# Re-laying a grouped circulant convolution on all 128 partitions, with one taps load per group and the second diagonal block copied on the vector engine

A Trainium2 kernel in raw Bass, reviewed for correctness before it was run.

## The reference

~~~python
import numpy as np
import jax
import jax.numpy as jnp
def _softmax(x, axis=-1):
    return jax.nn.softmax(x, axis=axis)
def _gelu(x):
    return jax.nn.gelu(x, approximate=True)
def _silu(x):
    return jax.nn.silu(x)
def _sigmoid(x):
    return jax.nn.sigmoid(x)
def _layernorm(x, axis=-1, eps=1e-5):
    m = jnp.mean(x, axis=axis, keepdims=True)
    v = jnp.var(x, axis=axis, keepdims=True)
    return (x - m) / jnp.sqrt(v + eps)
def _scatter_add(tgt, idx, src, axis=0):
    return tgt.at[idx].add(src)
def _segment_sum(src, seg, n):
    return jax.ops.segment_sum(src, seg, n)
kernel_name = 'mk_conv_preact_d1_conv_nchw384_624409'
def setup_inputs(seed: int = 0):
    np.random.seed(seed)
    _w = jnp.asarray
    def _rec_inputs():
        import jax
        import jax.numpy as jnp
        _gk = jax.random.key(seed)
        x = -0.0001476 + 0.9999 * jax.random.normal(jax.random.fold_in(_gk, 1), (32, 384, 56, 56), jnp.float32)
        return x
    x = _rec_inputs()
    def _L0_conv_setup():
        import jax, jax.numpy as jnp
        import numpy as np
        B, C, H, W = (32, 384, 56, 56)
        key = jax.random.key(seed)
        k1, k2, k3 = jax.random.split(key, 3)
        x = jax.random.normal(k1, (B, C, H, W), dtype=jnp.float32)
        weight = jax.random.normal(k2, (C, 1, H, 1), dtype=jnp.float32) * 0.02
        bias = jax.random.normal(k3, (C,), dtype=jnp.float32)
        return {'x': x, 'weight': weight, 'bias': bias}
    _L0_conv_all = _L0_conv_setup()
    _L0_conv_in = {k: v for k, v in _L0_conv_all.items() if k in ('weight', 'bias', )}
    del _L0_conv_all
    return {
        "x": x,
        "L0_conv_weight": _L0_conv_in["weight"],
        "L0_conv_bias": _L0_conv_in["bias"],
    }
def reference(x, L0_conv_weight, L0_conv_bias):
    import jax
    import jax.numpy as jnp
    def _L0_conv_ref(x, weight, bias):
        import jax, jax.numpy as jnp
        import numpy as np
        B, C, H, W = (32, 384, 56, 56)
        x_cat = jnp.concatenate([x, x[:, :, :-1, :]], axis=2)
        out = jax.lax.conv_general_dilated(x_cat, weight, window_strides=(1, 1), padding='VALID', dimension_numbers=('NCHW', 'OIHW', 'NCHW'), feature_group_count=x.shape[1])
        return out + bias[None, :, None, None]
    def _gn(v, G=32, eps=1e-5):
        B_, C_, H_, W_ = v.shape
        g = v.reshape(B_, G, C_ // G, H_, W_)
        m = jnp.mean(g, axis=(2, 3, 4), keepdims=True)
        s = jnp.var(g, axis=(2, 3, 4), keepdims=True)
        return ((g - m) / jnp.sqrt(s + eps)).reshape(v.shape)
    def _ln_c(v, eps=1e-6):
        m = jnp.mean(v, axis=1, keepdims=True)
        s = jnp.var(v, axis=1, keepdims=True)
        return (v - m) / jnp.sqrt(s + eps)
    def _ln_t(v, eps=1e-5):
        m = jnp.mean(v, axis=-1, keepdims=True)
        s = jnp.var(v, axis=-1, keepdims=True)
        return (v - m) / jnp.sqrt(s + eps)
    def _to_tokens(v):
        B_, C_, H_, W_ = v.shape
        return v.reshape(B_, C_, H_ * W_).transpose(0, 2, 1)
    def _from_tokens(t, like):
        B_, C_, H_, W_ = like.shape
        return t.transpose(0, 2, 1).reshape(B_, C_, H_, W_)
    x = x + _L0_conv_ref(_gn(x), L0_conv_weight, L0_conv_bias)
    return x
_drawn_inputs = setup_inputs
def setup_inputs(seed=0):
    import zlib
    import numpy as np
    out = dict(_drawn_inputs(seed))
    spreads = {}
    factors = {}
    for name, (base, spread) in spreads.items():
        noise = np.random.default_rng([zlib.crc32(name.encode()), seed]).standard_normal(out[name].shape)
        drawn = base * np.exp(spread * noise) if base else spread * noise
        out[name] = jnp.asarray(drawn.astype(out[name].dtype))
    for name, factor in factors.items():
        out[name] = (out[name] * factor).astype(out[name].dtype)
    return out
~~~

## The kernel before

This version passed the check below.

~~~python
import itertools
from contextlib import ExitStack
import concourse.bass as bass
from concourse import mybir
ALU = mybir.AluOpType
ACT = mybir.ActivationFunctionType
AXIS = mybir.AxisListType
F32 = mybir.dt.float32
B, C, H, W = 32, 384, 56, 56
GROUPS = 32
CG = C // GROUPS
EPS = 1e-5
PAR = 2
P = PAR * H
ROWS = 128
BP = 8
HALVES = 2
CH = CG // HALVES
ROW = CH * W
FREE = BP * ROW
N = BP * W
UNITS = GROUPS * B // (PAR * BP)
PER_GROUP = UNITS // GROUPS
COUNT = CG * H * W
SUBS = HALVES * BP * 2
BLOCK = H * CG
TAPS = PAR * BLOCK
XS = 6
NS = 2
RS = 4
BANKS = 6
KEEP = 4
LEAD_STATS = 3
LEAD_COEF = 2
LEAD_NORM = 1
DVE_CH = (0, 2, 4, 6, 8, 10)
ACT_CH = (1, 3, 5, 7, 9, 11)
def through(channels, u, c):
    return u * len(channels) + sum(k <= c for k in channels)
def build(nc, x, taps, bias, out):
    with ExitStack() as ctx:
        def sb(name, shape):
            return ctx.enter_context(nc.sbuf_tensor(name, shape, F32))
        def psum(name, shape):
            return ctx.enter_context(nc.psum_tensor(name, shape, F32))
        def sem(name):
            return ctx.enter_context(nc.semaphore(name))
        xt = sb("xt", [ROWS, XS, HALVES, FREE])
        xn = sb("xn", [P, NS, HALVES, FREE])
        kept = sb("kept", [P, KEEP, N])
        runs = sb("runs", [P, 2, TAPS])
        bias_all = sb("bias_all", [P, C])
        neg_mean = sb("neg_mean", [P, P])
        avg = sb("avg", [P, P])
        avg_dev = sb("avg_dev", [P, P])
        eps = sb("eps", [P, 1])
        warm = sb("warm", [P, 1])
        three_halves = sb("three_halves", [P, BP])
        st = sb("st", [P, RS, HALVES, BP, 6])
        mpart = sb("mpart", [P, BP, 2])
        msum = sb("msum", [P, RS, BP])
        nmean = sb("nmean", [P, RS, BP])
        dev = sb("dev", [P, RS, SUBS])
        var = sb("var", [P, RS, BP])
        std = sb("std", [P, RS, BP])
        r0 = sb("r0", [P, RS, BP])
        hv = sb("hv", [P, BP])
        newt = sb("newt", [P, BP])
        rstd = sb("rstd", [P, RS, BP])
        shift = sb("shift", [P, RS, BP])
        conv = [psum(f"conv{p}", [P, 512]) for p in range(BANKS)]
        p_mean = psum("p_mean", [P, 512])
        p_var = psum("p_var", [P, 512])
        x_loaded = [[sem(f"x_loaded{s}_{h}") for h in range(HALVES)] for s in range(XS)]
        out_stored = [[sem(f"out_stored{s}_{h}") for h in range(HALVES)] for s in range(XS)]
        taps_loaded = [sem(f"taps_loaded{s}") for s in range(2)]
        bias_loaded = sem("bias_loaded")
        consts_set = sem("consts_set")
        runs_zeroed = sem("runs_zeroed")
        pool_link = sem("pool_link")
        stats_ready = sem("stats_ready")
        msum_ready = sem("msum_ready")
        mean_ready = sem("mean_ready")
        nmean_ready = sem("nmean_ready")
        dev_ready = sem("dev_ready")
        pvar_ready = sem("pvar_ready")
        var_ready = sem("var_ready")
        std_ready = sem("std_ready")
        r0_ready = sem("r0_ready")
        coef_ready = sem("coef_ready")
        norm_ready = sem("norm_ready")
        conv_ready = sem("conv_ready")
        dve_taken = sem("dve_taken")
        act_evicted = sem("act_evicted")
        pool_added = sem("pool_added")
        def channel_of(tile, slot, c):
            half = tile[0:P, slot, c // CH, :].rearrange("k (b c w) -> k b c w", b=BP, c=CH)
            return half[:, :, c % CH, :]
        def bias_of(u, c):
            k = u // PER_GROUP * CG + c
            return bias_all[:, k:k + 1]
        def kept_of(u, c):
            return kept[:, (through(ACT_CH, u, c) - 1) % KEEP, :].rearrange("k (b w) -> k b w", b=BP)
        def bank(c):
            return conv[c % BANKS][:, 0:N]
        def bank_bw(c):
            return bank(c).rearrange("k (b w) -> k b w", b=BP)
        block = ctx.enter_context(nc.Block())
        @block.sync
        def _(sp):
            def load(n, h):
                if n >= UNITS:
                    return
                if n >= XS:
                    sp.wait_ge(out_stored[n % XS][h], 16 * (n // XS))
                sp.dma_start(xt[:, n % XS, h, :], x[n, :, h, :]).then_inc(x_loaded[n % XS][h], 16)
            def load_taps(g):
                for par in range(PAR):
                    sp.dma_start(runs[par * H:(par + 1) * H, g % 2, par * BLOCK:(par + 1) * BLOCK], taps[g]
                                 ).then_inc(taps_loaded[g % 2], 16)
            def store(u, h):
                last = (h + 1) * CH - 1
                sp.wait_ge(dve_taken, through(DVE_CH, u, last))
                sp.wait_ge(pool_added, through(ACT_CH, u, last))
                sp.dma_start(out[u, :, h, :], xt[0:P, u % XS, h, :]).then_inc(out_stored[u % XS][h], 16)
            for h in range(HALVES):
                load(0, h)
            for h in range(HALVES):
                load(1, h)
            sp.wait_ge(runs_zeroed, 1)
            load_taps(0)
            sp.dma_start(bias_all[:], bias.broadcast_to([P, C])).then_inc(bias_loaded, 16)
            for n in range(2, XS):
                for h in range(HALVES):
                    load(n, h)
                if n == 3:
                    load_taps(1)
            for u in range(UNITS):
                for h in range(HALVES):
                    store(u, h)
                    g = u // PER_GROUP + 2
                    if h == 1 and u % PER_GROUP == PER_GROUP - 1 and g < GROUPS:
                        load_taps(g)
                    if u >= 1:
                        load(u - 1 + XS, h)
            for s in range(XS):
                for h in range(HALVES):
                    sp.wait_ge(out_stored[s][h], 16 * len(range(s, UNITS, XS)))
        @block.gpsimd
        def _(pool):
            link = itertools.count(1)
            def chained(ins):
                ins.then_inc(pool_link, 1)
                pool.wait_ge(pool_link, next(link))
            chained(nc.gpsimd.memset(neg_mean[:], -1.0 / (H * SUBS // BP)))
            chained(nc.gpsimd.memset(avg[:], 1.0 / COUNT))
            chained(nc.gpsimd.memset(avg_dev[:], 1.0 / (H * SUBS // BP)))
            for m in (neg_mean, avg, avg_dev):
                chained(nc.gpsimd.affine_select(out=m[:, 0:H], in_=m[:, 0:H], compare_op=ALU.is_ge, fill=0.0,
                                                base=H - 1, pattern=[[0, H]], channel_multiplier=-1))
                nc.gpsimd.affine_select(out=m[:, H:P], in_=m[:, H:P], compare_op=ALU.is_ge, fill=0.0,
                                        base=-H, pattern=[[0, H]], channel_multiplier=1).then_inc(consts_set, 1)
            nc.gpsimd.memset(three_halves[:], 1.5).then_inc(consts_set, 1)
            pool.wait_ge(consts_set, 5)
            def add_means(n):
                r = n % RS
                pool.wait_ge(stats_ready, n + 1)
                chained(nc.gpsimd.tensor_tensor(
                    mpart[:], st[:, r, 0, :, :].rearrange("k b (e f) -> k b e f", e=2)[:, :, :, 1],
                    st[:, r, 1, :, :].rearrange("k b (e f) -> k b e f", e=2)[:, :, :, 1], ALU.add))
                nc.gpsimd.tensor_tensor(msum[:, r, :], mpart[:, :, 0], mpart[:, :, 1], ALU.add
                                        ).then_inc(msum_ready, 1)
            def deviations(n):
                r = n % RS
                pool.wait_ge(nmean_ready, n + 1)
                d = dev[:, r, :].rearrange("k (h b e) -> k h b e", h=HALVES, b=BP)
                for h in range(HALVES):
                    means = st[:, r, h, :, :].rearrange("k b (e f) -> k b e f", e=2)[:, :, :, 1]
                    nm = nmean[:, r, :].rearrange("k (b o) -> k b o", o=1).broadcast_to([P, BP, 2])
                    ins = nc.gpsimd.tensor_tensor(d[:, h], means, nm, ALU.add)
                    ins.then_inc(pool_link, 1)
                    top = next(link)
                pool.wait_ge(pool_link, top)
                nc.gpsimd.tensor_tensor(dev[:, r, :], dev[:, r, :], dev[:, r, :], ALU.mult).then_inc(dev_ready, 1)
            def newton(n):
                r = n % RS
                pool.wait_ge(var_ready, n + 1)
                chained(nc.gpsimd.tensor_scalar(hv[:], var[:, r, :], EPS, -0.5, ALU.add, ALU.mult))
                pool.wait_ge(r0_ready, n + 1)
                chained(nc.gpsimd.tensor_tensor(newt[:], r0[:, r, :], r0[:, r, :], ALU.mult))
                chained(nc.gpsimd.tensor_tensor(newt[:], newt[:], hv[:], ALU.mult))
                chained(nc.gpsimd.tensor_tensor(newt[:], newt[:], three_halves[:], ALU.add))
                chained(nc.gpsimd.tensor_tensor(rstd[:, r, :], newt[:], r0[:, r, :], ALU.mult))
                nc.gpsimd.tensor_tensor(shift[:, r, :], nmean[:, r, :], rstd[:, r, :], ALU.mult
                                        ).then_inc(coef_ready, 1)
            def add_x(u, c):
                pool.wait_ge(act_evicted, through(ACT_CH, u, c))
                cell = channel_of(xt, u % XS, c)
                nc.gpsimd.tensor_tensor(cell, cell, kept_of(u, c), ALU.add).then_inc(pool_added, 1)
            for n in range(LEAD_COEF):
                add_means(n)
                deviations(n)
                newton(n)
            add_means(LEAD_COEF)
            for u in range(UNITS):
                n = u + LEAD_COEF
                add_x(u, ACT_CH[0])
                if n < UNITS:
                    deviations(n)
                for c in ACT_CH[1:4]:
                    add_x(u, c)
                if n < UNITS:
                    newton(n)
                add_x(u, ACT_CH[4])
                if n + 1 < UNITS:
                    add_means(n + 1)
                add_x(u, ACT_CH[5])
        @block.vector
        def _(dve):
            nc.vector.memset(eps[:], EPS).then_inc(consts_set, 1)
            nc.vector.memset(runs[:], 0.0).then_inc(runs_zeroed, 1)
            def stats(n, k0, k1):
                for k in range(k0, k1):
                    h, b = k // BP, k % BP
                    if b == 0:
                        dve.wait_ge(x_loaded[n % XS][h], 16 * (n // XS) + 16)
                    ins = nc.vector.bn_stats(st[:, n % RS, h, b, :], xt[0:P, n % XS, h, b * ROW:(b + 1) * ROW])
                if k1 == HALVES * BP:
                    ins.then_inc(stats_ready, 1)
            def add_vars(n):
                dve.wait_ge(pvar_ready, n + 1)
                parts = p_var[:, n % RS * SUBS:(n % RS + 1) * SUBS]
                nc.vector.tensor_reduce(var[:, n % RS, :], parts.rearrange("k (h b e) -> k b h e", h=HALVES, b=BP),
                                        AXIS.XY, ALU.add).then_inc(var_ready, 1)
            def invert(n):
                dve.wait_ge(std_ready, n + 1)
                nc.vector.reciprocal(r0[:, n % RS, :], std[:, n % RS, :]).then_inc(r0_ready, 1)
            def take(u, c):
                dve.wait_ge(conv_ready, u * CG + c + 1)
                cell = channel_of(xt, u % XS, c)
                nc.vector.scalar_tensor_tensor(out=cell, in0=bank_bw(c), scalar=bias_of(u, c), in1=cell,
                                               op0=ALU.add, op1=ALU.add).then_inc(dve_taken, 1)
            ALL = HALVES * BP
            stats(0, 0, ALL)
            stats(1, 0, ALL // 2)
            add_vars(0)
            stats(1, ALL // 2, ALL * 3 // 4)
            invert(0)
            stats(1, ALL * 3 // 4, ALL)
            stats(2, 0, ALL // 2)
            add_vars(1)
            stats(2, ALL // 2, ALL * 3 // 4)
            invert(1)
            stats(2, ALL * 3 // 4, ALL)
            dve.wait_ge(bias_loaded, 16)
            ends = (3, 6, 8, 11, 13, 16)
            for u in range(UNITS):
                for k, c in enumerate(DVE_CH):
                    if u + LEAD_STATS < UNITS:
                        stats(u + LEAD_STATS, ends[k - 1] if k else 0, ends[k])
                    take(u, c)
                    if u + LEAD_COEF < UNITS:
                        if k == 3:
                            add_vars(u + LEAD_COEF)
                        if k == 4:
                            invert(u + LEAD_COEF)
        @block.scalar
        def _(act):
            def negmean(n):
                act.wait_ge(mean_ready, n + 1)
                nc.scalar.copy(nmean[:, n % RS, :], p_mean[:, n % RS * BP:(n % RS + 1) * BP]
                               ).then_inc(nmean_ready, 1)
            def root(n):
                act.wait_ge(var_ready, n + 1)
                nc.scalar.activation(std[:, n % RS, :], var[:, n % RS, :], ACT.Sqrt, bias=eps[:, 0:1]
                                     ).then_inc(std_ready, 1)
            def normalize(n, b0, b1):
                if b0 == 0:
                    act.wait_ge(coef_ready, n + 1)
                    if n >= NS:
                        act.wait_ge(conv_ready, (n - NS + 1) * CG)
                for b in range(b0, b1):
                    part = slice(b * ROW, (b + 1) * ROW)
                    ins = nc.scalar.activation(xn[:, n % NS, :, part], xt[0:P, n % XS, :, part], ACT.Identity,
                                               scale=rstd[:, n % RS, b:b + 1], bias=shift[:, n % RS, b:b + 1])
                if b1 == BP:
                    ins.then_inc(norm_ready, 1)
            def evict(u, c):
                act.wait_ge(conv_ready, u * CG + c + 1)
                if through(ACT_CH, u, c) > KEEP:
                    act.wait_ge(pool_added, through(ACT_CH, u, c) - KEEP)
                nc.scalar.activation(kept_of(u, c), bank_bw(c), ACT.Identity, bias=bias_of(u, c)
                                     ).then_inc(act_evicted, 1)
            act.wait_ge(consts_set, 5)
            nc.scalar.activation(warm[:], eps[:], ACT.Sqrt)
            negmean(0)
            root(0)
            negmean(1)
            normalize(0, 0, 2)
            root(1)
            normalize(0, 2, BP)
            act.wait_ge(bias_loaded, 16)
            for u in range(UNITS):
                n, m = u + LEAD_NORM, u + LEAD_COEF
                if n < UNITS:
                    normalize(n, 0, 2)
                evict(u, ACT_CH[0])
                if m < UNITS:
                    negmean(m)
                if n < UNITS:
                    normalize(n, 2, 4)
                evict(u, ACT_CH[1])
                if n < UNITS:
                    normalize(n, 4, 5)
                evict(u, ACT_CH[2])
                if n < UNITS:
                    normalize(n, 5, 7)
                evict(u, ACT_CH[3])
                if m < UNITS:
                    root(m)
                if n < UNITS:
                    normalize(n, 7, BP)
                for c in ACT_CH[4:]:
                    evict(u, c)
        @block.tensor
        def _(pe):
            def mean(n):
                pe.wait_ge(msum_ready, n + 1)
                nc.tensor.matmul(p_mean[:, n % RS * BP:(n % RS + 1) * BP], neg_mean[:], msum[:, n % RS, :],
                                 start=True, stop=True).then_inc(mean_ready, 1)
            def variance(n):
                r = n % RS
                dst = p_var[:, r * SUBS:(r + 1) * SUBS]
                squares = st[:, r].rearrange("k h b (e f) -> k (h b e) f", e=2)[:, :, 2]
                pe.wait_ge(dev_ready, n + 1)
                nc.tensor.matmul(dst, avg[:], squares, start=True, stop=False)
                nc.tensor.matmul(dst, avg_dev[:], dev[:, r, :], start=False, stop=True).then_inc(pvar_ready, 1)
            def convolve(u, c):
                if c == 0:
                    pe.wait_ge(norm_ready, u + 1)
                    if u % PER_GROUP == 0:
                        pe.wait_ge(taps_loaded[u // PER_GROUP % 2], 32 * (u // PER_GROUP // 2 + 1))
                before = u * CG + c - BANKS
                if before >= 0:
                    v, k = before // CG, before % CG
                    if k in DVE_CH:
                        pe.wait_ge(dve_taken, through(DVE_CH, v, k))
                    else:
                        pe.wait_ge(act_evicted, through(ACT_CH, v, k))
                lay = runs[:, u // PER_GROUP % 2, :].rearrange("k (m c) -> k m c", c=CG)
                nc.tensor.matmul(bank(c), lay[:, :, c], channel_of(xn, u % NS, c), start=True, stop=True
                                 ).then_inc(conv_ready, 1)
            pe.wait_ge(consts_set, 5)
            for n in range(LEAD_COEF):
                mean(n)
                variance(n)
            for u in range(UNITS):
                n = u + LEAD_COEF
                for c in range(CG):
                    convolve(u, c)
                    if n < UNITS:
                        if c == 2:
                            mean(n)
                        if c == 5:
                            variance(n)
def kernel(x, L0_conv_weight, L0_conv_bias):
    import numpy as np
    import concourse.bacc as bacc
    from concourse.bass_utils import run_bass_kernel_spmd
    x = np.asarray(x)
    xs = x.reshape(PER_GROUP, BP, PAR, GROUPS, HALVES, CH, H, W).transpose(3, 0, 2, 6, 4, 1, 5, 7)
    padded = np.zeros((UNITS, ROWS, HALVES, FREE), np.float32)
    padded[:, 0:P] = np.ascontiguousarray(xs).reshape(UNITS, P, HALVES, FREE)
    w = np.asarray(L0_conv_weight).reshape(GROUPS, CG, H)
    lag = (np.arange(H)[:, None] - np.arange(H)[None, :]) % H
    ws = np.ascontiguousarray(np.take(w, lag, axis=2).transpose(0, 2, 3, 1).reshape(GROUPS, H, BLOCK))
    bs = np.ascontiguousarray(np.asarray(L0_conv_bias).reshape(1, C))
    nc = bacc.Bacc("TRN2", target_bir_lowering=False, num_devices=1)
    arrays = {"x": padded, "taps": ws, "bias": bs}
    aps = [nc.dram_tensor(k, a.shape, F32, kind="ExternalInput").ap() for k, a in arrays.items()]
    out = nc.dram_tensor("out", (UNITS, P, HALVES, FREE), F32, kind="ExternalOutput").ap()
    build(nc, *aps, out)
    got = run_bass_kernel_spmd(nc, [arrays], core_ids=[0]).results[0]["out"]
    got = got.reshape(GROUPS, PER_GROUP, PAR, H, HALVES, BP, CH, W).transpose(1, 5, 2, 0, 4, 6, 3, 7)
    return np.ascontiguousarray(got).reshape(B, C, H, W)
~~~

## The change

The two batch halves of a unit move to 64-partition sides that start on quadrant boundaries, with eight zero partitions at each outer end. The first half is rotated, so that partition k holds row k modulo 56 and one 64-row circulant serves both sides. Each group's taps then arrive in a single DMA to the upper side, and the vector engine copies them to the lower side, where the old version issued two DMAs. The averaging matrices, the host packing and the output store are adapted to the new partition map.

~~~diff
--- before.py
+++ after.py
@@ -10,10 +10,12 @@
 GROUPS = 32
 CG = C // GROUPS
 EPS = 1e-5
 PAR = 2
-P = PAR * H
-ROWS = 128
+P = 128
+SIDE = P // PAR
+EDGE = SIDE - H
+DATA = PAR * H
 BP = 8
 HALVES = 2
 CH = CG // HALVES
 ROW = CH * W
@@ -22,9 +24,10 @@
 UNITS = GROUPS * B // (PAR * BP)
 PER_GROUP = UNITS // GROUPS
 COUNT = CG * H * W
 SUBS = HALVES * BP * 2
-BLOCK = H * CG
+BLOCK = SIDE * CG
+RUN = H * CG
 TAPS = PAR * BLOCK
 XS = 6
 NS = 2
 RS = 4
@@ -44,9 +47,9 @@
         def psum(name, shape):
             return ctx.enter_context(nc.psum_tensor(name, shape, F32))
         def sem(name):
             return ctx.enter_context(nc.semaphore(name))
-        xt = sb("xt", [ROWS, XS, HALVES, FREE])
+        xt = sb("xt", [P, XS, HALVES, FREE])
         xn = sb("xn", [P, NS, HALVES, FREE])
         kept = sb("kept", [P, KEEP, N])
         runs = sb("runs", [P, 2, TAPS])
         bias_all = sb("bias_all", [P, C])
@@ -76,8 +79,9 @@
         taps_loaded = [sem(f"taps_loaded{s}") for s in range(2)]
         bias_loaded = sem("bias_loaded")
         consts_set = sem("consts_set")
         runs_zeroed = sem("runs_zeroed")
+        taps_laid = sem("taps_laid")
         pool_link = sem("pool_link")
         stats_ready = sem("stats_ready")
         msum_ready = sem("msum_ready")
         mean_ready = sem("mean_ready")
@@ -114,16 +118,14 @@
                 if n >= XS:
                     sp.wait_ge(out_stored[n % XS][h], 16 * (n // XS))
                 sp.dma_start(xt[:, n % XS, h, :], x[n, :, h, :]).then_inc(x_loaded[n % XS][h], 16)
             def load_taps(g):
-                for par in range(PAR):
-                    sp.dma_start(runs[par * H:(par + 1) * H, g % 2, par * BLOCK:(par + 1) * BLOCK], taps[g]
-                                 ).then_inc(taps_loaded[g % 2], 16)
+                sp.dma_start(runs[SIDE:P, g % 2, BLOCK:BLOCK + RUN], taps[g]).then_inc(taps_loaded[g % 2], 16)
             def store(u, h):
                 last = (h + 1) * CH - 1
                 sp.wait_ge(dve_taken, through(DVE_CH, u, last))
                 sp.wait_ge(pool_added, through(ACT_CH, u, last))
-                sp.dma_start(out[u, :, h, :], xt[0:P, u % XS, h, :]).then_inc(out_stored[u % XS][h], 16)
+                sp.dma_start(out[u, :, h, :], xt[EDGE:EDGE + DATA, u % XS, h, :]).then_inc(out_stored[u % XS][h], 16)
             for h in range(HALVES):
                 load(0, h)
             for h in range(HALVES):
                 load(1, h)
@@ -155,14 +157,18 @@
             chained(nc.gpsimd.memset(neg_mean[:], -1.0 / (H * SUBS // BP)))
             chained(nc.gpsimd.memset(avg[:], 1.0 / COUNT))
             chained(nc.gpsimd.memset(avg_dev[:], 1.0 / (H * SUBS // BP)))
             for m in (neg_mean, avg, avg_dev):
-                chained(nc.gpsimd.affine_select(out=m[:, 0:H], in_=m[:, 0:H], compare_op=ALU.is_ge, fill=0.0,
-                                                base=H - 1, pattern=[[0, H]], channel_multiplier=-1))
-                nc.gpsimd.affine_select(out=m[:, H:P], in_=m[:, H:P], compare_op=ALU.is_ge, fill=0.0,
-                                        base=-H, pattern=[[0, H]], channel_multiplier=1).then_inc(consts_set, 1)
+                chained(nc.gpsimd.memset(m[:, 0:EDGE], 0.0))
+                chained(nc.gpsimd.memset(m[:, EDGE + DATA:P], 0.0))
+                for first in (EDGE, SIDE):
+                    cols = m[:, first:first + H]
+                    chained(nc.gpsimd.affine_select(out=cols, in_=cols, compare_op=ALU.is_ge, fill=0.0,
+                                                    base=-first, pattern=[[0, H]], channel_multiplier=1))
+                    chained(nc.gpsimd.affine_select(out=cols, in_=cols, compare_op=ALU.is_ge, fill=0.0,
+                                                    base=first + H - 1, pattern=[[0, H]], channel_multiplier=-1))
             nc.gpsimd.memset(three_halves[:], 1.5).then_inc(consts_set, 1)
-            pool.wait_ge(consts_set, 5)
+            pool.wait_ge(consts_set, 2)
             def add_means(n):
                 r = n % RS
                 pool.wait_ge(stats_ready, n + 1)
                 chained(nc.gpsimd.tensor_tensor(
@@ -226,8 +232,13 @@
                         dve.wait_ge(x_loaded[n % XS][h], 16 * (n // XS) + 16)
                     ins = nc.vector.bn_stats(st[:, n % RS, h, b, :], xt[0:P, n % XS, h, b * ROW:(b + 1) * ROW])
                 if k1 == HALVES * BP:
                     ins.then_inc(stats_ready, 1)
+            def lay_out(g):
+                dve.wait_ge(taps_loaded[g % 2], 16 * (g // 2 + 1))
+                side = runs[SIDE:P, g % 2, BLOCK:BLOCK + RUN]
+                nc.vector.tensor_copy(runs[0:SIDE, g % 2, 0:RUN], side)
+                nc.vector.tensor_copy(runs[0:SIDE, g % 2, RUN:BLOCK], side[:, 0:BLOCK - RUN]).then_inc(taps_laid, 1)
             def add_vars(n):
                 dve.wait_ge(pvar_ready, n + 1)
                 parts = p_var[:, n % RS * SUBS:(n % RS + 1) * SUBS]
                 nc.vector.tensor_reduce(var[:, n % RS, :], parts.rearrange("k (h b e) -> k b h e", h=HALVES, b=BP),
@@ -246,8 +257,9 @@
             add_vars(0)
             stats(1, ALL // 2, ALL * 3 // 4)
             invert(0)
             stats(1, ALL * 3 // 4, ALL)
+            lay_out(0)
             stats(2, 0, ALL // 2)
             add_vars(1)
             stats(2, ALL // 2, ALL * 3 // 4)
             invert(1)
@@ -258,8 +270,10 @@
                 for k, c in enumerate(DVE_CH):
                     if u + LEAD_STATS < UNITS:
                         stats(u + LEAD_STATS, ends[k - 1] if k else 0, ends[k])
                     take(u, c)
+                    if k == 1 and u % PER_GROUP == PER_GROUP - 1 and u + 1 < UNITS:
+                        lay_out((u + 1) // PER_GROUP)
                     if u + LEAD_COEF < UNITS:
                         if k == 3:
                             add_vars(u + LEAD_COEF)
                         if k == 4:
@@ -290,9 +304,9 @@
                 if through(ACT_CH, u, c) > KEEP:
                     act.wait_ge(pool_added, through(ACT_CH, u, c) - KEEP)
                 nc.scalar.activation(kept_of(u, c), bank_bw(c), ACT.Identity, bias=bias_of(u, c)
                                      ).then_inc(act_evicted, 1)
-            act.wait_ge(consts_set, 5)
+            act.wait_ge(consts_set, 2)
             nc.scalar.activation(warm[:], eps[:], ACT.Sqrt)
             negmean(0)
             root(0)
             negmean(1)
@@ -338,9 +352,9 @@
             def convolve(u, c):
                 if c == 0:
                     pe.wait_ge(norm_ready, u + 1)
                     if u % PER_GROUP == 0:
-                        pe.wait_ge(taps_loaded[u // PER_GROUP % 2], 32 * (u // PER_GROUP // 2 + 1))
+                        pe.wait_ge(taps_laid, u // PER_GROUP + 1)
                 before = u * CG + c - BANKS
                 if before >= 0:
                     v, k = before // CG, before % CG
                     if k in DVE_CH:
@@ -349,9 +363,9 @@
                         pe.wait_ge(act_evicted, through(ACT_CH, v, k))
                 lay = runs[:, u // PER_GROUP % 2, :].rearrange("k (m c) -> k m c", c=CG)
                 nc.tensor.matmul(bank(c), lay[:, :, c], channel_of(xn, u % NS, c), start=True, stop=True
                                  ).then_inc(conv_ready, 1)
-            pe.wait_ge(consts_set, 5)
+            pe.wait_ge(consts_set, 2)
             for n in range(LEAD_COEF):
                 mean(n)
                 variance(n)
             for u in range(UNITS):
@@ -368,18 +382,22 @@
     import concourse.bacc as bacc
     from concourse.bass_utils import run_bass_kernel_spmd
     x = np.asarray(x)
     xs = x.reshape(PER_GROUP, BP, PAR, GROUPS, HALVES, CH, H, W).transpose(3, 0, 2, 6, 4, 1, 5, 7)
-    padded = np.zeros((UNITS, ROWS, HALVES, FREE), np.float32)
-    padded[:, 0:P] = np.ascontiguousarray(xs).reshape(UNITS, P, HALVES, FREE)
+    xs = np.ascontiguousarray(xs).reshape(UNITS, PAR, H, HALVES, FREE)
+    padded = np.zeros((UNITS, P, HALVES, FREE), np.float32)
+    padded[:, EDGE:SIDE] = np.roll(xs[:, 0], -EDGE, axis=1)
+    padded[:, SIDE:SIDE + H] = xs[:, 1]
     w = np.asarray(L0_conv_weight).reshape(GROUPS, CG, H)
-    lag = (np.arange(H)[:, None] - np.arange(H)[None, :]) % H
-    ws = np.ascontiguousarray(np.take(w, lag, axis=2).transpose(0, 2, 3, 1).reshape(GROUPS, H, BLOCK))
+    lag = (np.arange(SIDE)[:, None] - np.arange(H)[None, :]) % H
+    ws = np.ascontiguousarray(np.take(w, lag, axis=2).transpose(0, 2, 3, 1).reshape(GROUPS, SIDE, RUN))
     bs = np.ascontiguousarray(np.asarray(L0_conv_bias).reshape(1, C))
     nc = bacc.Bacc("TRN2", target_bir_lowering=False, num_devices=1)
     arrays = {"x": padded, "taps": ws, "bias": bs}
     aps = [nc.dram_tensor(k, a.shape, F32, kind="ExternalInput").ap() for k, a in arrays.items()]
-    out = nc.dram_tensor("out", (UNITS, P, HALVES, FREE), F32, kind="ExternalOutput").ap()
+    out = nc.dram_tensor("out", (UNITS, DATA, HALVES, FREE), F32, kind="ExternalOutput").ap()
     build(nc, *aps, out)
     got = run_bass_kernel_spmd(nc, [arrays], core_ids=[0]).results[0]["out"]
+    got = got.reshape(UNITS, PAR, H, HALVES, FREE)
+    got = np.stack([np.roll(got[:, 0], EDGE, axis=1), got[:, 1]], axis=1)
     got = got.reshape(GROUPS, PER_GROUP, PAR, H, HALVES, BP, CH, W).transpose(1, 5, 2, 0, 4, 6, 3, 7)
     return np.ascontiguousarray(got).reshape(B, C, H, W)
~~~

## The check

The check is the build for the chip, then a run in the instruction-level simulator with its race detector on. The run must end, and the outputs must be finite and agree with the reference within bounds. The ways it can end:

A. it passes
B. a data race: two accesses to the same memory (SBUF, PSUM or DRAM) that nothing orders, a PSUM bank conflict among them
C. a semaphore race: a wait that different increments can meet, or an increment or clear that is not ordered with a wait and can change what the wait sees
D. deadlock or hang: instructions wait on each other for ever, whether the build finds the cycle, the simulator stops, or the run times out
E. NaN or inf turns up in an output or on the way
F. wrong values: finite, but they differ from the reference by more than the check allows
G. a read of memory that was never written or still holds another tile's data, or an access out of bounds
H. the build refuses the kernel: no space, an operand or instruction that the hardware rules do not allow, or a check of the builder such as low-precision accumulation
I. the chip stops the program with an error

## The review, before the run

Constants: `SIDE`=64, `EDGE`=8, `DATA`=112, `BLOCK`=768, `RUN`=672, `TAPS`=1536, `UNITS`=64, `PER_GROUP`=2.

**Layout.** `np.roll(xs[:, 0], -EDGE)` at partitions 8..63 puts row k%56 on partition k. The upper side holds rows 0..55 on 64..119.
- `lag` gives w[(k-m)%56] for k in 0..63 and m in 0..55. The upper block is therefore the circulant.
- Below, the first `tensor_copy` fills m=0..55. The second fills m=56..63 from columns 0..7, and (k-(m-56))%56 = (k-m)%56, so these are correct.
- Off-diagonal blocks keep the initial memset zeros; no later write touches them.
- The store takes partitions 8..119. `np.roll(..., EDGE)` brings row j back from partition j, or from 56+j when j<8.

**Edge partitions.** Partitions 0..7 have nonzero stationary rows, so `xn` must be zero there.
- x is loaded as zero on all 128 rows for every unit, which also wipes what `take` and `add_x` left in the slot.
- `neg_mean` columns 0..7 and 120..127 are zeroed, so nmean=0 and shift=0.
- Variance is 0, std is sqrt(1e-5), and rstd is finite at about 316. Hence `xn` = 0·316+0 = 0, with no NaN or infinity.

**Averaging matrices.** The two selects keep k≥first and k≤first+55. That is 8..63 for the lower columns and 64..119 for the upper. Every memset and select is `chained`.

**consts_set.** It now receives one increment from `three_halves` and one from `eps`, and all waits ask for 2. The pool increment follows its waits on `pool_link`, so PE sees finished matrices.

**taps_loaded.** There is one DMA of 16 per group, and group g waits for 16*(g//2+1). `load_taps(g+2)` is issued only after the last store of group g, which follows `lay_out(g)` and all its convolutions. No two increments are in flight on one semaphore.

**taps_laid.** `lay_out(0)` runs in the prologue; u=1,3,…,61 give groups 1..31. PE waits for `u // PER_GROUP + 1`, at most 32, and 32 increments occur. The increment sits on the second copy and the first precedes it on the same in-order queue. This is the pattern of `stats`, which passed.

**Reuse of `runs`.** `lay_out(g)` overwrites the lower half of slot g%2 after waiting for the group-g DMA. That DMA was issued after `dve_taken` and `pool_added` covered every channel of group g-2, so PE has finished with the slot. PE is then on group g-1 in the other slot. PE's read of the DMA-written half is ordered through the DVE wait and `taps_laid`.

**Deadlock.** This is the place that deserves the least trust: DVE now blocks in unit 2g-1 for a DMA that SP issues after `store(2g-3, 1)`.
- That store needs `pool_added` for unit 2g-3. The pool there needs `stats_ready` for 2g, `var_ready` and `r0_ready` for 2g-1; DVE produced all of these during unit 2g-3.
- ACT and PE work for that unit needs only DVE work of the same unit or earlier.
- Groups 0 and 1 are loaded in the SP prologue, with nothing waiting on takes. No cycle exists.

**Hardware rules.** The copy reads partitions 64..127 and writes 0..63, both quadrant-aligned starts. It has one SBUF input, so the Trainium skill's Vector engine hang over two inputs in different quadrants does not apply. The start at partition 8 appears only in a DMA.

**Space.** SBUF adds up to about 197.7 KB per partition: xt 129,024, xn 43,008, runs 12,288, kept 7,168, the rest about 6.2 KB. The skill's SBUF page gives about 208 KiB usable on trn2, so it fits. It would not fit 192 KiB, which is the only build doubt. PSUM remains eight banks.

**Unchanged and safe.** The `xt` slot hand-over through `out_stored`, the bank rotation over `BANKS`, and the `p_mean`/`p_var` ordering still hold. The arithmetic is the same fp32 sum plus exact zeros.

Chances: A 91%, B 2%, C 1%, D 1%, E 1%, F 1%, G 1%, H 2%, I 0%.

Forecast: A

## The result

The version passed the check. It also gave the right result on a Trainium2 chip.

## Which parts matter

Each of these was run through the same check:

- the change without its part at lines 125 to 164 (from `sp.dma_start(out[u, :, h, :], xt[0:P, u % XS, h, :]).then_inc(out_stor`) of the kernel before: was refused by the build ("AssertionError: in_.size() = 344064, out.size() = 301056 in_.shape = (128, 2688), out.shape = (112, 2688) /   line 394, in kernel: build(nc, *aps, out) /   line 113, in build: @block.sync")
- the change without its part at lines 294 to 342 (from `act.wait_ge(consts_set, 5)`) of the kernel before: deadlocked ("DeadlockException: Deadlock detected! / simulate(): machine quiescent with 53 timeline(s) still parked — deadlock: /   core 0 I-2980: parked on SemWait { wait: SyncWait { sync_type: semaphore, id: 136, ant_name: Some("pvar_ready"), wait_mode: sem_ge_imm, wait_value: Some(1), wait_reg: None }, receive_overhead_ns: 7 }")

## Why

The version passed the check. The places that could have broken it are closed as follows.

**Edge partitions.** The stationary operand has nonzero rows on 0..7, and on 120..127 as well, because `taps[g]` fills 64 rows from `SIDE`. The sums are right only if `xn` is zero there.
- Every load moves all 128 rows of `padded`, so each trip writes zeros over what `take` and `add_x` left in the slot.
- `memset(m[:, 0:EDGE], 0.0)` and `memset(m[:, EDGE + DATA:P], 0.0)` make mean and variance 0 on those partitions.
- `rstd` is then about 316 and finite, and `shift` is 0, so `xn` is exactly 0.
- Loading only 112 rows would have left the edge partitions unwritten on a slot's first trip and holding the residue of the slot's previous unit after that (not run).

**The circulant.** With `np.roll(xs[:, 0], -EDGE)` partition k holds row k%56, so one table (k−m)%56 serves both sides. The second copy in `lay_out` gives columns 56..63 the values of columns 0..7. Leaving out the roll back on the host would have returned finite but rotated rows (not run).

**Taps hand-over.** One DMA adds 16, and DVE waits for `16 * (g // 2 + 1)`. PE waits for `u // PER_GROUP + 1` on `taps_laid`, which gets 1 + 31 = 32 increments against a highest wait of 32. The DMA for group g follows the stores of group g−2, and those wait for `dve_taken` and `pool_added`. PE has therefore finished with that slot before the DMA or the copies write it.

**No new cycle.** DVE in unit 2g−1 waits for a DMA that SP issues after `store(2g-3, 1)`. That store needs only work that DVE finished in unit 2g−3 or earlier. Groups 0 and 1 are loaded in the SP prologue.

**Semaphore counts.** `consts_set` now gets two increments, from `three_halves` and from `eps`. The run without lines 294 to 342 shows what stale counts do. By the diff's line numbers that part holds ACT's `act.wait_ge(consts_set, 5)` and PE's old `taps_loaded` wait. In code order:
1. ACT stands at `act.wait_ge(consts_set, 5)`, ahead of `negmean(0)`.
2. Pool's `deviations(0)` comes after `add_means(0)` and waits for `nmean_ready`, which `negmean(0)` raises.
3. PE's `variance(0)` comes after `mean(0)` and waits for `dev_ready`.
4. DVE's `add_vars(0)` comes after the first half of `stats(1)` and waits for `pvar_ready` 1.

So DVE waits for PE, PE for Pool, Pool for ACT, and ACT for a count that stops at 2. The tool message shown names only the `pvar_ready` wait; the rest is read from the code. PE's old wait for 32 would also have stalled. Slot 0 has 16 until group 2 loads, and that load follows group 0's stores. This run did not get that far: `variance(0)`, which raises `pvar_ready`, stands ahead of PE's first `convolve`, and the parked wait is for `pvar_ready` 1.

**Store slice.** The run without lines 125 to 164 was refused with `in_.shape = (128, 2688), out.shape = (112, 2688)`. It stopped there, so it says nothing about the averaging matrices in the same part.

**Space.** The SBUF tensors add up to 197,672 bytes per partition, and the build accepted them.

The evidence does not test the edge zeroing, the roll or the `taps_laid` wait one at a time.

## On a chip

The version also gave the right result on a Trainium2 chip, so for these inputs little stays open. The Trainium skill's Vector engine page warns of a stale same-engine read-after-write without a wait and of a hang behind an instruction with two SBUF inputs in different quadrants. By the code, the two copies in `lay_out` read one source and write disjoint columns, and each has a single SBUF input; no other vector instruction here has two SBUF tensor inputs, since `take` reads `in0` from PSUM. Neither warning applies to the copies.

## The review in hindsight

The forecast was right. The deciding step was the deadlock trace, which the review called the place that deserves the least trust. It paired `lay_out` in unit 2g−1 with the DMA issued after `store(2g-3, 1)`, then listed what that store needs and found it all produced by unit 2g−3. The count on `consts_set`, one increment from `three_halves` and one from `eps`, is the number that the leave-out deadlock turns on.

There is one real gap. The review says "Partitions 0..7 have nonzero stationary rows" and bases the need for zero `xn` on that. `runs[SIDE:P, g % 2, BLOCK:BLOCK + RUN]` receives 64 rows, so partitions 120..127 have nonzero rows too. The argument still covers them, since the zero load covers all 128 rows and the review names columns 120..127 as zeroed.

The space doubt was sized correctly: 197,672 bytes exceeds 192 KiB and fits the roughly 208 KiB that the skill's SBUF page gives. The build accepted it.

## What to carry to other kernels

When a change alters how many increments a semaphore gets, recount every wait on it in every engine: here a part left at the old counts deadlocked, and the tool named a semaphore several waits away from the stale one. When a tile grows padding partitions, check that every DMA slice follows the new map and that the padding holds zeros on every trip, not only the first. When a new copy step makes an engine wait for a DMA, name the event after which that DMA is issued and list what that event needs from the waiting engine.
